# A change to a kernel

A Trainium2 kernel in Tile for eight cores. Each change is traced through the code before it is run; then its result is given, and at the end why.

## The inputs

From the reference program:

~~~python
kernel_name = 'mk_seq_postln_d1_jaxref_r2_810fc7'
_drawn_inputs = setup_float32
def setup_float32(seed: int=0):
    np.random.seed(seed)
    _w = jnp.asarray
    def _L0_attn_setup():
        import jax, jax.numpy as jnp
        import numpy as np
        NUM_HEADS = 16
        key = jax.random.key(0)
        kx, kq, kk, kv = jax.random.split(key, 4)
        N, S, D = (2, 2048, 512)
        scale = 1.0 / np.sqrt(D)
        x = jax.random.normal(kx, (N, S, D), dtype=jnp.float32)
        Wq = jax.random.normal(kq, (D, D), dtype=jnp.float32) * scale
        Wk = jax.random.normal(kk, (D, D), dtype=jnp.float32) * scale
        Wv = jax.random.normal(kv, (D, D), dtype=jnp.float32) * scale
        return {'x': x, 'Wq': Wq, 'Wk': Wk, 'Wv': Wv}
    _L0_attn_in = _L0_attn_setup()
    def _L0_ffn_setup():
        import jax, jax.numpy as jnp
        import numpy as np
        MAX_VAL = 100.0
        key = jax.random.key(0)
        k1, k2, k3 = jax.random.split(key, 3)
        B, S, D_IN, D_OUT = (4, 4096, 512, 512)
        x = jax.random.normal(k1, (B, S, D_IN), dtype=jnp.float32)
        weights = jax.random.normal(k2, (D_OUT, D_IN), dtype=jnp.float32)
        scale = jnp.ones((D_OUT,), dtype=jnp.float32)
        bias = jax.random.normal(k3, (D_OUT,), dtype=jnp.float32)
        return {'x': x, 'weights': weights, 'scale': scale, 'bias': bias}
    _L0_ffn_in = _L0_ffn_setup()
    _d = {'L0_attn_x': _L0_attn_in['x'], 'L0_attn_Wq': _L0_attn_in['Wq'], 'L0_attn_Wk': _L0_attn_in['Wk'], 'L0_attn_Wv': _L0_attn_in['Wv'], 'L0_ffn_weights': _L0_ffn_in['weights'], 'L0_ffn_scale': _L0_ffn_in['scale'], 'L0_ffn_bias': _L0_ffn_in['bias']}
    _x0 = _d['L0_attn_x']
    _d['L0_attn_x'] = jax.random.normal(jax.random.fold_in(jax.random.key(0), 1), (4, 2048, 512), dtype=_x0.dtype)
    del _x0
    return _d
def setup_float32(seed=0):
    import zlib
    import numpy as np
    out = dict(_drawn_inputs(seed))
    spreads = {'L0_ffn_scale': (1.0, 0.2)}
    factors = {}
    for name, (base, spread) in spreads.items():
        noise = np.random.default_rng([zlib.crc32(name.encode()), seed]).standard_normal(out[name].shape)
        drawn = base * np.exp(spread * noise) if base else spread * noise
        out[name] = jnp.asarray(drawn.astype(out[name].dtype))
    for name, factor in factors.items():
        out[name] = (out[name] * factor).astype(out[name].dtype)
    return out
def setup_inputs():
    return {k: jnp.asarray(v).astype(jnp.bfloat16) for k, v in setup_float32(0).items()}
~~~

## The kernel

This version passes the check below.

~~~python
from concourse import mybir, bass
N_CORES = 8
BLOCKS = [(0, 0, 512), (0, 512, 512), (1, 0, 512), (1, 512, 512), (2, 0, 512), (2, 512, 512),
          (3, 0, 512), (3, 512, 256), (3, 768, 256)]
RING = 32
def input_shard_spec():
    return {}
def kernel(tc, ins, outs):
    nc = tc.nc
    bf = mybir.dt.bfloat16
    f32 = mybir.dt.float32
    ACT = mybir.ActivationFunctionType
    ALU = mybir.AluOpType
    ET = mybir.EngineType
    PSUM = bass.MemoryType.PSUM
    x = ins["L0_attn_x"]
    Wq, Wk, Wv = ins["L0_attn_Wq"], ins["L0_attn_Wk"], ins["L0_attn_Wv"]
    Wf, fs, fb = ins["L0_ffn_weights"], ins["L0_ffn_scale"], ins["L0_ffn_bias"]
    out = outs[0]
    out_rows = out[:, :, :].rearrange("n s d -> (n s) d").rearrange("(r t p) d -> t p r d", r=8, p=128)
    scale = 1.0 / (32.0 ** 0.5)
    xf = x[:, :, :].rearrange("n s d -> (n s) d")
    pid = nc.sync.partition_id()
    own = nc.sync.snap(pid * 1024)
    oth = nc.sync.snap((pid // 2) * 2048 + ((pid + 1) % 2) * 1024)
    import contextlib
    with contextlib.ExitStack() as es:
        const = es.enter_context(tc.tile_pool(name="const", bufs=1))
        work = es.enter_context(tc.tile_pool(name="work", bufs=3))
        psS = es.enter_context(tc.tile_pool(name="psS", bufs=1, space=PSUM))
        psO = es.enter_context(tc.tile_pool(name="psO", bufs=1, space=PSUM))
        Wqk = const.tile([128, 8, 512], bf, name="Wqk")
        WqT, WkT = Wqk[:, 0:4, :], Wqk[:, 4:8, :]
        WvT = const.tile([128, 4, 512], bf, name="WvT")
        WfT = const.tile([128, 4, 512], bf, name="WfT")
        xTs = [const.tile([128, 8, 512], bf, name=f"xT{j}") for j in range(2)]
        xT = [xTs[j // 2][:, 4 * (j % 2):4 * (j % 2) + 4, :] for j in range(4)]
        KT = const.tile([128, 4, 2048], bf, name="KT")
        QT = const.tile([128, 4, 1024], bf, name="QT")
        V = const.tile([128, 16, 512], bf, name="V")
        ring = const.tile([128, RING, 512], bf, name="ring")
        xr = const.tile([128, 8, 512], bf, name="xr")
        w0 = [ring[:, 24 + i, :] for i in range(3)]
        scb = const.tile([128, 512], bf, name="scb")
        brow = const.tile([128, 512], bf, name="brow")
        orow = const.tile([128, 128], bf, name="orow")
        ident = const.tile([128, 128], bf, name="ident")
        sel = const.tile([128, 4], bf, name="sel")
        ones = const.tile([128, 32], bf, name="ones")
        mhalf = const.tile([128, 4], f32, name="mhalf")
        nc.scalar.preload_act_table_set("natural_log_exp_and_others")
        nc.sync.dma_start(out=w0[0], in_=Wk[0:128, :])
        nc.sync.dma_start(out=w0[1], in_=Wq[0:128, :])
        nc.sync.dma_start(out=xr[:, 0:4, :], in_=xf[bass.ds(own, 512), :].rearrange("(t p) d -> p t d", p=128))
        nc.sync.dma_start(out=w0[2], in_=Wv[0:128, :])
        def load_wT(dst, src, r0, r1):
            for c in range(4):
                nc.sync.dma_start_transpose(dst[:, c, r0:r1], src[r0:r1, c * 128:(c + 1) * 128])
        def load_xT(ck):
            base = own if ck < 2 else oth
            for c in range(4):
                nc.sync.dma_start_transpose(xT[ck][:, c, :],
                                            xf[bass.ds(base + (ck % 2) * 512, 512), c * 128:(c + 1) * 128])
        load_xT(1)
        load_xT(2)
        load_xT(3)
        load_wT(WqT, Wq, 128, 512)
        load_wT(WkT, Wk, 128, 512)
        load_wT(WvT, Wv, 128, 512)
        load_wT(WfT, Wf, 0, 512)
        nc.sync.dma_start(out=xr[:, 4:8, :], in_=xf[bass.ds(own + 512, 512), :].rearrange("(t p) d -> p t d", p=128))
        warm = const.tile([128, 256], bf, name="warm")
        nc.vector.memset(warm[:], 0.0)
        nc.gpsimd.memset(ident[:], 0.0)
        nc.gpsimd.affine_select(out=ident[:], in_=ident[:], compare_op=ALU.not_equal, fill=1.0,
                                base=0, pattern=[[-1, 128]], channel_multiplier=1)
        nc.vector.memset(ones[:], 1.0)
        nc.vector.memset(mhalf[:], -0.5)
        nc.gpsimd.memset(sel[:], 0.0)
        nc.gpsimd.affine_select(out=sel[:], in_=sel[:], compare_op=ALU.not_equal, fill=1.0,
                                base=0, pattern=[[-32, 4]], channel_multiplier=1)
        nc.vector.memset(brow[:], 0.0)
        nc.vector.memset(orow[:], 0.0)
        nc.vector.memset(orow[0:1, :], 1.0)
        nc.gpsimd.dma_start(out=brow[0:1, :], in_=fb[:].rearrange("(a d) -> a d", a=1))
        nc.gpsimd.dma_start(out=scb[:], in_=fs[:].rearrange("(a d) -> a d", a=1).to_broadcast([128, 512]))
        def misc(shape=(128, 512)):
            return psO.tile(list(shape), f32, name="misc", tag="misc")
        def proj_K(g, ck, ps=None):
            p = ps if ps is not None else misc()
            for c in range(4):
                nc.tensor.matmul(p[:, :], lhsT=WkT[:, c, g * 128:(g + 1) * 128], rhs=xT[ck][:, c, :],
                                 start=(c == 0), stop=(c == 3))
            nc.vector.tensor_copy(KT[:, g, ck * 512:(ck + 1) * 512], p[:, :])
        def proj_Q(g, j, act=False, ps=None):
            p = ps if ps is not None else misc()
            for c in range(4):
                nc.tensor.matmul(p[:, :], lhsT=WqT[:, c, g * 128:(g + 1) * 128], rhs=xT[j][:, c, :],
                                 start=(c == 0), stop=(c == 3))
            if act:
                nc.scalar.copy(QT[:, g, j * 512:(j + 1) * 512], p[:, :])
            else:
                nc.vector.tensor_copy(QT[:, g, j * 512:(j + 1) * 512], p[:, :])
        def proj_V(g, ck):
            p = misc((128, 4, 128))
            for i in range(4):
                for c in range(4):
                    nc.tensor.matmul(p[:, i, :], lhsT=xT[ck][:, c, i * 128:(i + 1) * 128],
                                     rhs=WvT[:, c, g * 128:(g + 1) * 128],
                                     start=(c == 0), stop=(c == 3), skip_group_check=True)
            nc.vector.tensor_copy(V[:, ck * 4:(ck + 1) * 4, g * 128:(g + 1) * 128], p[:])
        def prep_ffn(c):
            t = work.tile([128, 512], bf, name="wsgn", tag="wsgn")
            nc.vector.tensor_scalar(t[:], WfT[:, c, :], scalar1=0.0, scalar2=2.0, op0=ALU.is_ge, op1=ALU.mult)
            nc.vector.scalar_tensor_tensor(WfT[:, c, :], t[:], -1.0, scb[:], op0=ALU.add, op1=ALU.mult)
        units = []
        ustart = []
        for bi, (g, q0, qn) in enumerate(BLOCKS):
            m = 512 // qn
            ustart.append(len(units))
            for kg in range(16 // m):
                for h in range(4):
                    units.append((bi, g, kg, h, q0, qn, m))
        ustart.append(len(units))
        n_units = len(units)
        chunks = []
        s = 0
        sz = 3
        while s < n_units:
            e = min(s + sz, n_units)
            chunks.append((s, e))
            s = e
            sz = 5 - sz
        S_tiles = {}
        pvt = {}
        def emit_S(ci):
            s, e = chunks[ci]
            big = ci % 2 == 0
            t = psS.tile([128, 3 if big else 2, 512], f32, name="SA" if big else "SB", tag="SA" if big else "SB")
            S_tiles[ci] = t
            mm = max(units[u][6] for u in range(s, e))
            for k in range(mm):
                for u in range(s, e):
                    bi, g, kg, h, q0, qn, m = units[u]
                    if k >= m:
                        continue
                    kt = kg * m + k
                    nc.tensor.matmul(t[:, u - s, k * qn:(k + 1) * qn],
                                     lhsT=KT[32 * h:32 * h + 32, g, kt * 128:(kt + 1) * 128],
                                     rhs=QT[32 * h:32 * h + 32, g, q0:q0 + qn],
                                     start=True, stop=True, skip_group_check=True)
        def emit_exp(ci):
            s, e = chunks[ci]
            t = S_tiles.pop(ci)
            a = s
            while a < e:
                b = min(e, (a // RING + 1) * RING)
                nc.scalar.activation(ring[:, a % RING:a % RING + (b - a), :], t[:, a - s:b - s, :], ACT.Exp, scale=scale)
                a = b
        def emit_PV(s, e):
            for u in range(s, e):
                bi, g, kg, h, q0, qn, m = units[u]
                if kg == 0 and h == 0:
                    pvt[bi] = (psO.tile([128, 512], f32, name="pv", tag="pv"),
                                    psO.tile([128, 512], f32, name="sm", tag="sm"))
            mm = max(units[u][6] for u in range(s, e))
            for k in range(mm):
                for u in range(s, e):
                    bi, g, kg, h, q0, qn, m = units[u]
                    if k >= m:
                        continue
                    kt = kg * m + k
                    pv = pvt[bi][0]
                    nc.tensor.matmul(pv[32 * h:32 * h + 32, 0:qn],
                                     lhsT=V[:, kt, g * 128 + h * 32:g * 128 + h * 32 + 32],
                                     rhs=ring[:, u % RING, k * qn:(k + 1) * qn],
                                     start=(kt == 0), stop=(kt == 15), skip_group_check=True)
        def emit_add(o):
            bi, g, kg, h, q0, qn, m = units[o * 8]
            r0 = (o * 8) % RING
            pa = work.tile([128, 2048], bf, name="pa", tag="pa", bufs=2)
            if m == 1:
                nc.vector.tensor_tensor(pa[:].rearrange("p (a b) -> p a b", a=4), ring[:, r0:r0 + 4, :],
                                        ring[:, r0 + 4:r0 + 8, :], op=ALU.add)
            else:
                nc.vector.tensor_tensor(pa[:].rearrange("p (a b) -> p a b", a=8), ring[:, r0:r0 + 8, 0:256],
                                        ring[:, r0:r0 + 8, 256:512], op=ALU.add)
            return pa
        def emit_sum(o, pa):
            bi, g, kg, h, q0, qn, m = units[o * 8]
            sm = pvt[bi][1]
            n_o = (16 // m) * 4 // 8
            oo = o - ustart[bi] // 8
            if m == 1:
                todo = [[pa[:, hh * 512:(hh + 1) * 512] for hh in range(4)]]
            else:
                parts = 256 // qn
                todo = []
                for a in range(2):
                    for k in range(parts):
                        todo.append([pa[:, (a * 4 + hh) * 256 + k * qn:(a * 4 + hh) * 256 + (k + 1) * qn] for hh in range(4)])
            for i, row in enumerate(todo):
                for hh in range(4):
                    nc.tensor.matmul(sm[32 * hh:32 * hh + 32, 0:qn], lhsT=ones[:], rhs=row[hh],
                                     start=(oo == 0 and i == 0), stop=(oo == n_o - 1 and i == len(todo) - 1),
                                     skip_group_check=True)
        def group_evac(bi, g, q0, qn, act=False):
            pv, sm = pvt.pop(bi)
            aT = work.tile([128, 512], bf, name="aT", tag="aT", bufs=2)
            sT = work.tile([128, 512], bf, name="sT", tag="sT", bufs=2)
            nc.vector.tensor_copy(sT[:, 0:qn], sm[:, 0:qn])
            if act:
                nc.scalar.copy(aT[:, 0:qn], pv[:, 0:qn])
            else:
                nc.vector.tensor_copy(aT[:, 0:qn], pv[:, 0:qn])
            return aT, sT
        def group_rows(bi, g, q0, qn, aT, sT, alloc=misc):
            nt = qn // 128
            p = alloc((128, 4, 4))
            for t in range(nt):
                nc.tensor.matmul(p[:, t, :], lhsT=sT[:, t * 128:(t + 1) * 128], rhs=sel[:], start=True, stop=True,
                                 skip_group_check=True)
            rc = work.tile([128, 4, 4], f32, name="rc", tag="rc")
            nc.vector.reciprocal(rc[:, 0:nt, :], p[:, 0:nt, :])
            return rc
        def group_rows2(bi, g, q0, qn, aT, rc, alloc=misc):
            nt = qn // 128
            p = alloc((128, 4, 128))
            for t in range(nt):
                nc.tensor.matmul(p[:, t, :], lhsT=aT[:, t * 128:(t + 1) * 128], rhs=ident[:], start=True, stop=True,
                                 skip_group_check=True)
            t0 = q0 // 128
            an = work.tile([128, 4, 128], f32, name="an", tag="an", bufs=2)
            nc.vector.tensor_tensor(an[:, 0:nt, :].rearrange("p t (h e) -> p t h e", h=4),
                                    p[:, 0:nt, :].rearrange("p t (h e) -> p t h e", h=4),
                                    rc[:, 0:nt, :].unsqueeze(3).to_broadcast([128, nt, 4, 32]), op=ALU.mult)
            eng = nc.vector if g == 3 else nc.gpsimd
            eng.tensor_tensor(out=xr[:, t0:t0 + nt, g * 128:(g + 1) * 128], in0=an[:, 0:nt, :],
                              in1=xr[:, t0:t0 + nt, g * 128:(g + 1) * 128], op=ALU.add)
        def ln_stats(src, tag):
            nt = len(src)
            mv = work.tile([128, 4, 2], f32, name="mv" + tag, tag="mv" + tag)
            for t in range(nt):
                st = work.tile([128, 6], f32, name="st", tag="st")
                nc.vector.bn_stats(st[:], src[t])
                nc.vector.bn_aggr(mv[:, t, :], st[:])
            rs = work.tile([128, 4], f32, name="rs" + tag, tag="rs" + tag)
            nc.gpsimd.tensor_scalar(rs[:, 0:nt], mv[:, 0:nt, 1], scalar1=1e-5, scalar2=None, op0=ALU.add)
            nc.gpsimd.tensor_tensor(out=rs[:, 0:nt], in0=rs[:, 0:nt], in1=mhalf[:, 0:nt], op=ALU.pow)
            return mv, rs
        def ln_apply(dst, src, mv, rs, t):
            nc.vector.tensor_scalar(dst, src, scalar1=mv[:, t, 0:1], scalar2=rs[:, t:t + 1],
                                    op0=ALU.subtract, op1=ALU.mult)
        evs = [xTs[0], xTs[1], Wqk] + [const.tile([128, 8, 512], bf, name=f"ev{t}") for t in range(5)]
        evs = [evs[3], evs[4], evs[5], evs[6], evs[7], evs[0], evs[1], evs[2]]
        hb = {}
        hT = {}
        h2 = {}
        l1 = {}
        l2 = {}
        def ln1_stats(t):
            l1[t] = ln_stats([xr[:, t, :]], "a")
        def ln1_apply(t):
            hb[t] = work.tile([128, 512], bf, name="hb", tag="hb", bufs=4)
            ln_apply(hb[t][:], xr[:, t, :], *l1.pop(t), 0)
        def h_tr(t, alloc=misc, act=False):
            p = alloc((128, 4, 128))
            for c in range(4):
                nc.tensor.matmul(p[:, c, :], lhsT=hb[t][:, c * 128:(c + 1) * 128], rhs=ident[:], start=True, stop=True,
                                 skip_group_check=True)
            hT[t] = work.tile([128, 4, 128], bf, name="hT", tag="hT", bufs=2)
            if act:
                nc.scalar.copy(hT[t][:], p[:, :, :])
            else:
                nc.vector.tensor_copy(hT[t][:], p[:, :, :])
        def ffn(t, alloc=misc):
            p = alloc((128, 512))
            for c in range(4):
                nc.tensor.matmul(p[:, :], lhsT=hT[t][:, c, :], rhs=WfT[:, c, :], start=(c == 0), stop=False)
            nc.tensor.matmul(p[:, :], lhsT=orow[:], rhs=brow[:], start=False, stop=True)
            y = work.tile([128, 512], f32, name="y", tag="y", bufs=2)
            nc.vector.tensor_scalar(y[:], p[:, :], scalar1=100.0, scalar2=-100.0, op0=ALU.min, op1=ALU.max)
            h2[t] = work.tile([128, 512], f32, name="h2", tag="h2", bufs=3)
            nc.vector.tensor_tensor(out=h2[t][:], in0=y[:], in1=hb[t][:], op=ALU.add)
            l2[t] = ln_stats([h2[t][:]], "b")
        ccs = {}
        def open_cc():
            cm = tc.collective(replica_groups=[list(range(8))], shared_outs=[e[:] for e in evs], sems=8)
            ccs["cc"] = es.enter_context(cm)
        def send(t):
            cc = ccs["cc"]
            fo = work.tile([128, 512], bf, name="fo", tag="fo", bufs=3)
            ln_apply(fo[:], h2[t][:], *l2.pop(t), 0)
            inc = cc.remote_dma_broadcast_einops(evs[t][:], fo[:], remote_sem=cc.sems[t], repeat="R p f -> S p R f")
            cc.wait_inc(cc.sems[t], inc, acquire=[evs[t][:]])
            nc.sync.dma_start(out=out_rows[t], in_=evs[t][:])
        fill = []
        def at(it, fn):
            fill.append((it, len(fill), fn))
        def run_fill(it, n=100):
            fill.sort(key=lambda z: (z[0], z[1]))
            while fill and n and fill[0][0] <= it:
                fill.pop(0)[2]()
                n -= 1
        def bank(i):
            if i < 3:
                return psS.tile([128, 3, 512], f32, name="SA", tag="SA")
            return psS.tile([128, 2, 512], f32, name="SB", tag="SB")
        with tc.manual_schedule(engines={ET.PE, ET.Activation, ET.DVE}):
            def po(tag):
                return psO.tile([128, 512], f32, name=tag, tag=tag)
            wm = po("misc")
            for i in range(22):
                nc.tensor.matmul(wm[:, 0:256], lhsT=warm[:, 0:128], rhs=warm[:, 0:256], start=True, stop=True,
                                 skip_group_check=True)
            def tr4(ps, srcs):
                for i, sr in enumerate(srcs):
                    nc.tensor.matmul(ps[:, i * 128:(i + 1) * 128], lhsT=sr, rhs=ident[:],
                                     start=True, stop=True, skip_group_check=True)
            def as4(ps):
                return ps.rearrange("p (c d) -> p c d", c=4)
            p = po("pv")
            tr4(p, [w0[0][:, c * 128:(c + 1) * 128] for c in range(4)])
            nc.vector.tensor_copy(WkT[:, :, 0:128], as4(p[:]))
            p = po("sm")
            tr4(p, [w0[1][:, c * 128:(c + 1) * 128] for c in range(4)])
            nc.scalar.copy(WqT[:, :, 0:128], as4(p[:]))
            spots = [bank(0)[:, 0, :], bank(3)[:, 0, :], po("misc"), po("pv")]
            for c in range(4):
                tr4(spots[c], [xr[:, t, c * 128:(c + 1) * 128] for t in range(4)])
                if c % 2 == 0:
                    nc.vector.tensor_copy(xT[0][:, c, :], spots[c][:, :])
                else:
                    nc.scalar.copy(xT[0][:, c, :], spots[c][:, :])
            proj_K(0, 0, ps=po("sm"))
            proj_Q(0, 0, act=True, ps=bank(3)[:, 0, :])
            def wv0():
                m0 = misc()
                tr4(m0, [w0[2][:, c * 128:(c + 1) * 128] for c in range(4)])
                nc.vector.tensor_copy(WvT[:, :, 0:128], as4(m0[:]))
            at(0, wv0)
            at(0, lambda: proj_V(0, 0))
            for i, fn in enumerate([lambda: proj_K(0, 1), lambda: proj_V(0, 1), lambda: proj_K(0, 2),
                                    lambda: proj_V(0, 2), lambda: proj_K(0, 3), lambda: proj_V(0, 3),
                                    lambda: proj_Q(0, 1)]):
                at([1, 3, 4, 6, 7, 9, 11][i], fn)
            for g in range(1, 4):
                b = int(ustart[2 * g] / 5)
                at(b - 6, lambda g=g: proj_Q(g, 0))
                at(b - 4, lambda g=g: proj_K(g, 0))
                at(b - 2, lambda g=g: proj_V(g, 0))
                at(b + 0, lambda g=g: proj_K(g, 1))
                at(b + 2, lambda g=g: proj_V(g, 1))
                at(b + 4, lambda g=g: proj_K(g, 2))
                at(b + 5, lambda g=g: proj_V(g, 2))
                at(b + 7, lambda g=g: proj_K(g, 3))
                at(b + 9, lambda g=g: proj_V(g, 3))
                at(b + 11, lambda g=g: proj_Q(g, 1))
            for c in range(4):
                at(40 + 2 * c, lambda c=c: prep_ffn(c))
            at(92, open_cc)
            def tail(st):
                run_fill(10 ** 9)
                g, q0, qn = BLOCKS[-1]
                cnt = [0]
                def alloc(shape):
                    cnt[0] += 1
                    tg = ["pv", "sm", "misc", "SA", "SB"][cnt[0] % 5]
                    if tg == "SA":
                        p = bank(0)[:, 0, :]
                    elif tg == "SB":
                        p = bank(3)[:, 0, :]
                    else:
                        p = po(tg)
                    if len(shape) == 3:
                        n = shape[1] * shape[2]
                        return p[:, 0:n].rearrange("p (a b) -> p a b", a=shape[1])
                    return p
                rc = group_rows(0, g, q0, qn, st["a"], st["s"], alloc)
                group_rows2(0, g, q0, qn, st["a"], rc, alloc)
                ts = list(range(q0 // 128, (q0 + qn) // 128))
                for fn in (ln1_stats, ln1_apply, lambda t: h_tr(t, alloc, True), lambda t: ffn(t, alloc), send):
                    for t in ts:
                        fn(t)
            n_it = (len(chunks) + 1) // 2
            next_pv = 0
            gi = 0
            pas = []
            it = 0
            while gi < len(BLOCKS) or fill:
                if 2 * it < len(chunks):
                    emit_S(2 * it)
                    emit_exp(2 * it)
                run_fill(it)
                if 2 * it + 1 < len(chunks):
                    emit_S(2 * it + 1)
                    emit_exp(2 * it + 1)
                if it > 0 and gi < len(BLOCKS):
                    for o in pas:
                        emit_sum(*o)
                    pas = []
                    if next_pv == ustart[gi + 1]:
                        g, q0, qn = BLOCKS[gi]
                        st = {}
                        st["a"], st["s"] = group_evac(gi, g, q0, qn, act=gi == len(BLOCKS) - 1)
                        def r1(bi=gi, g=g, q0=q0, qn=qn, st=st):
                            st["r"] = group_rows(bi, g, q0, qn, st["a"], st["s"])
                        def r2(bi=gi, g=g, q0=q0, qn=qn, st=st):
                            group_rows2(bi, g, q0, qn, st["a"], st["r"])
                        if gi == len(BLOCKS) - 1:
                            gi += 1
                            tail(st)
                            break
                        at(it + 1, r1)
                        at(it + 2, r2)
                        if g == 3:
                            t0, nt = q0 // 128, qn // 128
                            for t in range(nt):
                                b = it + 2 + 2 * t
                                at(b, lambda t=t0 + t: ln1_stats(t))
                                at(b + 1, lambda t=t0 + t: ln1_apply(t))
                                at(b + 2, lambda t=t0 + t: h_tr(t))
                                at(b + 3, lambda t=t0 + t: ffn(t))
                                at(b + 4, lambda t=t0 + t: send(t))
                        gi += 1
                    else:
                        avail = chunks[min(2 * it - 1, len(chunks) - 1)][1]
                        e = min(avail // 4 * 4, ustart[gi + 1])
                        if e > next_pv:
                            emit_PV(next_pv, e)
                        for o in range(next_pv // 8, e // 8):
                            pas.append((o, emit_add(o)))
                        next_pv = e
                it += 1
~~~

## The check

Each version is built for the chip and then run in the instruction-level simulator with its race detector on. The run must end, and the outputs must be finite and agree with the reference within bounds. A version can fail by a data race, a semaphore race, a deadlock, NaN or inf, wrong values, a read of memory that it has not written, or a refusal by the build. The simulator fills memory that was never written with NaN and refuses most reads of bytes that still belong to an earlier tile. Tile gives a tile its slot at its first write; tiles of one tag take their slots in the order in which the code first writes them, while other ready work may be reordered; a deadlock over slots is found when the kernel is built.

## Change 1, to the kernel above

~~~diff
--- before.py
+++ after.py
@@ -1,7 +1,7 @@
 from concourse import mybir, bass
 N_CORES = 8
-BLOCKS = [(0, 0, 512), (0, 512, 512), (1, 0, 512), (1, 512, 512), (2, 0, 512), (2, 512, 512),
-          (3, 0, 512), (3, 512, 256), (3, 768, 256)]
+BLOCKS = [(0, 0, 512), (0, 512, 512), (1, 0, 512), (1, 512, 512), (2, 0, 512), (3, 0, 512),
+          (2, 512, 512), (3, 512, 256), (3, 768, 256)]
 RING = 32
 def input_shard_spec():
     return {}
@@ -86,12 +86,18 @@
         nc.gpsimd.dma_start(out=scb[:], in_=fs[:].rearrange("(a d) -> a d", a=1).to_broadcast([128, 512]))
         def misc(shape=(128, 512)):
             return psO.tile(list(shape), f32, name="misc", tag="misc")
+        late = []
+        def later(fn):
+            late.append(fn)
+        def run_late():
+            while late:
+                late.pop(0)()
         def proj_K(g, ck, ps=None):
             p = ps if ps is not None else misc()
             for c in range(4):
                 nc.tensor.matmul(p[:, :], lhsT=WkT[:, c, g * 128:(g + 1) * 128], rhs=xT[ck][:, c, :],
                                  start=(c == 0), stop=(c == 3))
-            nc.vector.tensor_copy(KT[:, g, ck * 512:(ck + 1) * 512], p[:, :])
+            later(lambda: nc.vector.tensor_copy(KT[:, g, ck * 512:(ck + 1) * 512], p[:, :]))
         def proj_Q(g, j, act=False, ps=None):
             p = ps if ps is not None else misc()
             for c in range(4):
@@ -100,7 +106,7 @@
             if act:
                 nc.scalar.copy(QT[:, g, j * 512:(j + 1) * 512], p[:, :])
             else:
-                nc.vector.tensor_copy(QT[:, g, j * 512:(j + 1) * 512], p[:, :])
+                later(lambda: nc.vector.tensor_copy(QT[:, g, j * 512:(j + 1) * 512], p[:, :]))
         def proj_V(g, ck):
             p = misc((128, 4, 128))
             for i in range(4):
@@ -108,7 +114,7 @@
                     nc.tensor.matmul(p[:, i, :], lhsT=xT[ck][:, c, i * 128:(i + 1) * 128],
                                      rhs=WvT[:, c, g * 128:(g + 1) * 128],
                                      start=(c == 0), stop=(c == 3), skip_group_check=True)
-            nc.vector.tensor_copy(V[:, ck * 4:(ck + 1) * 4, g * 128:(g + 1) * 128], p[:])
+            later(lambda: nc.vector.tensor_copy(V[:, ck * 4:(ck + 1) * 4, g * 128:(g + 1) * 128], p[:]))
         def prep_ffn(c):
             t = work.tile([128, 512], bf, name="wsgn", tag="wsgn")
             nc.vector.tensor_scalar(t[:], WfT[:, c, :], scalar1=0.0, scalar2=2.0, op0=ALU.is_ge, op1=ALU.mult)
@@ -221,7 +227,7 @@
                 nc.tensor.matmul(p[:, t, :], lhsT=sT[:, t * 128:(t + 1) * 128], rhs=sel[:], start=True, stop=True,
                                  skip_group_check=True)
             rc = work.tile([128, 4, 4], f32, name="rc", tag="rc")
-            nc.vector.reciprocal(rc[:, 0:nt, :], p[:, 0:nt, :])
+            later(lambda: nc.vector.reciprocal(rc[:, 0:nt, :], p[:, 0:nt, :]))
             return rc
         def group_rows2(bi, g, q0, qn, aT, rc, alloc=misc):
             nt = qn // 128
@@ -230,13 +236,15 @@
                 nc.tensor.matmul(p[:, t, :], lhsT=aT[:, t * 128:(t + 1) * 128], rhs=ident[:], start=True, stop=True,
                                  skip_group_check=True)
             t0 = q0 // 128
-            an = work.tile([128, 4, 128], f32, name="an", tag="an", bufs=2)
-            nc.vector.tensor_tensor(an[:, 0:nt, :].rearrange("p t (h e) -> p t h e", h=4),
-                                    p[:, 0:nt, :].rearrange("p t (h e) -> p t h e", h=4),
-                                    rc[:, 0:nt, :].unsqueeze(3).to_broadcast([128, nt, 4, 32]), op=ALU.mult)
-            eng = nc.vector if g == 3 else nc.gpsimd
-            eng.tensor_tensor(out=xr[:, t0:t0 + nt, g * 128:(g + 1) * 128], in0=an[:, 0:nt, :],
-                              in1=xr[:, t0:t0 + nt, g * 128:(g + 1) * 128], op=ALU.add)
+            def fin():
+                an = work.tile([128, 4, 128], f32, name="an", tag="an", bufs=2)
+                nc.vector.tensor_tensor(an[:, 0:nt, :].rearrange("p t (h e) -> p t h e", h=4),
+                                        p[:, 0:nt, :].rearrange("p t (h e) -> p t h e", h=4),
+                                        rc[:, 0:nt, :].unsqueeze(3).to_broadcast([128, nt, 4, 32]), op=ALU.mult)
+                eng = nc.vector if bi == len(BLOCKS) - 1 else nc.gpsimd
+                eng.tensor_tensor(out=xr[:, t0:t0 + nt, g * 128:(g + 1) * 128], in0=an[:, 0:nt, :],
+                                  in1=xr[:, t0:t0 + nt, g * 128:(g + 1) * 128], op=ALU.add)
+            later(fin)
         def ln_stats(src, tag):
             nt = len(src)
             mv = work.tile([128, 4, 2], f32, name="mv" + tag, tag="mv" + tag)
@@ -248,8 +256,8 @@
             nc.gpsimd.tensor_scalar(rs[:, 0:nt], mv[:, 0:nt, 1], scalar1=1e-5, scalar2=None, op0=ALU.add)
             nc.gpsimd.tensor_tensor(out=rs[:, 0:nt], in0=rs[:, 0:nt], in1=mhalf[:, 0:nt], op=ALU.pow)
             return mv, rs
-        def ln_apply(dst, src, mv, rs, t):
-            nc.vector.tensor_scalar(dst, src, scalar1=mv[:, t, 0:1], scalar2=rs[:, t:t + 1],
+        def ln_apply(dst, src, mv, rs, t, eng):
+            eng.tensor_scalar(dst, src, scalar1=mv[:, t, 0:1], scalar2=rs[:, t:t + 1],
                                     op0=ALU.subtract, op1=ALU.mult)
         evs = [xTs[0], xTs[1], Wqk] + [const.tile([128, 8, 512], bf, name=f"ev{t}") for t in range(5)]
         evs = [evs[3], evs[4], evs[5], evs[6], evs[7], evs[0], evs[1], evs[2]]
@@ -260,9 +268,9 @@
         l2 = {}
         def ln1_stats(t):
             l1[t] = ln_stats([xr[:, t, :]], "a")
-        def ln1_apply(t):
+        def ln1_apply(t, eng):
             hb[t] = work.tile([128, 512], bf, name="hb", tag="hb", bufs=4)
-            ln_apply(hb[t][:], xr[:, t, :], *l1.pop(t), 0)
+            ln_apply(hb[t][:], xr[:, t, :], *l1.pop(t), 0, eng)
         def h_tr(t, alloc=misc, act=False):
             p = alloc((128, 4, 128))
             for c in range(4):
@@ -272,25 +280,28 @@
             if act:
                 nc.scalar.copy(hT[t][:], p[:, :, :])
             else:
-                nc.vector.tensor_copy(hT[t][:], p[:, :, :])
-        def ffn(t, alloc=misc):
+                later(lambda: nc.vector.tensor_copy(hT[t][:], p[:, :, :]))
+        def ffn(t, alloc=misc, eng=None):
             p = alloc((128, 512))
             for c in range(4):
                 nc.tensor.matmul(p[:, :], lhsT=hT[t][:, c, :], rhs=WfT[:, c, :], start=(c == 0), stop=False)
             nc.tensor.matmul(p[:, :], lhsT=orow[:], rhs=brow[:], start=False, stop=True)
-            y = work.tile([128, 512], f32, name="y", tag="y", bufs=2)
-            nc.vector.tensor_scalar(y[:], p[:, :], scalar1=100.0, scalar2=-100.0, op0=ALU.min, op1=ALU.max)
-            h2[t] = work.tile([128, 512], f32, name="h2", tag="h2", bufs=3)
-            nc.vector.tensor_tensor(out=h2[t][:], in0=y[:], in1=hb[t][:], op=ALU.add)
+            def fin():
+                y = work.tile([128, 512], f32, name="y", tag="y", bufs=2)
+                nc.vector.tensor_scalar(y[:], p[:, :], scalar1=100.0, scalar2=-100.0, op0=ALU.min, op1=ALU.max)
+                h2[t] = work.tile([128, 512], f32, name="h2", tag="h2", bufs=3)
+                (eng or nc.gpsimd).tensor_tensor(out=h2[t][:], in0=y[:], in1=hb[t][:], op=ALU.add)
+            later(fin)
+        def ln2_stats(t):
             l2[t] = ln_stats([h2[t][:]], "b")
         ccs = {}
         def open_cc():
             cm = tc.collective(replica_groups=[list(range(8))], shared_outs=[e[:] for e in evs], sems=8)
             ccs["cc"] = es.enter_context(cm)
-        def send(t):
+        def send(t, eng):
             cc = ccs["cc"]
             fo = work.tile([128, 512], bf, name="fo", tag="fo", bufs=3)
-            ln_apply(fo[:], h2[t][:], *l2.pop(t), 0)
+            ln_apply(fo[:], h2[t][:], *l2.pop(t), 0, eng)
             inc = cc.remote_dma_broadcast_einops(evs[t][:], fo[:], remote_sem=cc.sems[t], repeat="R p f -> S p R f")
             cc.wait_inc(cc.sems[t], inc, acquire=[evs[t][:]])
             nc.sync.dma_start(out=out_rows[t], in_=evs[t][:])
@@ -333,6 +344,7 @@
                 else:
                     nc.scalar.copy(xT[0][:, c, :], spots[c][:, :])
             proj_K(0, 0, ps=po("sm"))
+            run_late()
             proj_Q(0, 0, act=True, ps=bank(3)[:, 0, :])
             def wv0():
                 m0 = misc()
@@ -344,23 +356,28 @@
                                     lambda: proj_V(0, 2), lambda: proj_K(0, 3), lambda: proj_V(0, 3),
                                     lambda: proj_Q(0, 1)]):
                 at([1, 3, 4, 6, 7, 9, 11][i], fn)
+            first = {1: 2, 2: 4, 3: 5}
+            second = {1: 3, 2: 6, 3: 7}
+            order = []
             for g in range(1, 4):
-                b = int(ustart[2 * g] / 5)
-                at(b - 6, lambda g=g: proj_Q(g, 0))
-                at(b - 4, lambda g=g: proj_K(g, 0))
-                at(b - 2, lambda g=g: proj_V(g, 0))
-                at(b + 0, lambda g=g: proj_K(g, 1))
-                at(b + 2, lambda g=g: proj_V(g, 1))
-                at(b + 4, lambda g=g: proj_K(g, 2))
-                at(b + 5, lambda g=g: proj_V(g, 2))
-                at(b + 7, lambda g=g: proj_K(g, 3))
-                at(b + 9, lambda g=g: proj_V(g, 3))
-                at(b + 11, lambda g=g: proj_Q(g, 1))
-            for c in range(4):
-                at(40 + 2 * c, lambda c=c: prep_ffn(c))
-            at(92, open_cc)
+                u0 = ustart[first[g]]
+                order.append((u0 / 5 - 3, lambda g=g: proj_Q(g, 0)))
+                order.append((min(ustart[second[g]] / 5 - 3, 72), lambda g=g: proj_Q(g, 1)))
+                for ck in range(4):
+                    order.append(((u0 + 16 * ck) / 5 - 2.5, lambda g=g, ck=ck: proj_K(g, ck)))
+                    order.append(((u0 + 16 * ck) / 5 - 1.5, lambda g=g, ck=ck: proj_V(g, ck)))
+            order.sort(key=lambda z: z[0])
+            slot = 10.0 ** 9
+            for dl, fn in reversed(order):
+                slot = min(slot - 1.5, dl)
+                at(int(slot), fn)
+            for c in range(4):
+                at(66 + 2 * c, lambda c=c: later(lambda: prep_ffn(c)))
+            at(78, open_cc)
             def tail(st):
-                run_fill(10 ** 9)
+                while fill:
+                    run_fill(fill[0][0])
+                    run_late()
                 g, q0, qn = BLOCKS[-1]
                 cnt = [0]
                 def alloc(shape):
@@ -376,12 +393,17 @@
                         n = shape[1] * shape[2]
                         return p[:, 0:n].rearrange("p (a b) -> p a b", a=shape[1])
                     return p
-                rc = group_rows(0, g, q0, qn, st["a"], st["s"], alloc)
-                group_rows2(0, g, q0, qn, st["a"], rc, alloc)
+                bi = len(BLOCKS) - 1
+                rc = group_rows(bi, g, q0, qn, st["a"], st["s"], alloc)
+                run_late()
+                group_rows2(bi, g, q0, qn, st["a"], rc, alloc)
+                run_late()
                 ts = list(range(q0 // 128, (q0 + qn) // 128))
-                for fn in (ln1_stats, ln1_apply, lambda t: h_tr(t, alloc, True), lambda t: ffn(t, alloc), send):
+                for fn in (ln1_stats, lambda t: ln1_apply(t, nc.vector), lambda t: h_tr(t, alloc, True),
+                           lambda t: ffn(t, alloc, nc.vector), ln2_stats, lambda t: send(t, nc.vector)):
                     for t in ts:
                         fn(t)
+                        run_late()
             n_it = (len(chunks) + 1) // 2
             next_pv = 0
             gi = 0
@@ -415,13 +437,13 @@
                         at(it + 2, r2)
                         if g == 3:
                             t0, nt = q0 // 128, qn // 128
+                            step = 4 if nt == 4 else 1
                             for t in range(nt):
-                                b = it + 2 + 2 * t
-                                at(b, lambda t=t0 + t: ln1_stats(t))
-                                at(b + 1, lambda t=t0 + t: ln1_apply(t))
+                                b = it + 3 + step * t
+                                at(b, lambda t=t0 + t: later(lambda: (ln1_stats(t), ln1_apply(t, nc.gpsimd))))
                                 at(b + 2, lambda t=t0 + t: h_tr(t))
                                 at(b + 3, lambda t=t0 + t: ffn(t))
-                                at(b + 4, lambda t=t0 + t: send(t))
+                                at(b + 4, lambda t=t0 + t: later(lambda: (ln2_stats(t), send(t, nc.gpsimd))))
                         gi += 1
                     else:
                         avail = chunks[min(2 * it - 1, len(chunks) - 1)][1]
@@ -431,4 +453,5 @@
                         for o in range(next_pv // 8, e // 8):
                             pas.append((o, emit_add(o)))
                         next_pv = e
+                run_late()
                 it += 1
~~~

### Trace

1. Hunks in order.
 - `BLOCKS`: (3,0,512) becomes block 5 and (2,512,512) block 6.
 - `later`/`run_late`: a list of deferred closures.
 - `proj_K`, `proj_Q`, `proj_V`: DVE copies out of tag `misc` (one PSUM slot) into KT, QT, V are deferred.
 - `group_rows`, `group_rows2`: the reciprocal and the normalise/add are deferred; the xr add moves to GpSimd except in the last block.
 - `ln_apply`, `ln1_apply`, `send`: engine argument. `h_tr`, `ffn`: evacuation deferred; h2 add on GpSimd; `ln2_stats` split off.
 - Start: `run_late()` after `proj_K(0, 0)`. Projections placed by a backward pass; `prep_ffn` at 66 to 72; `open_cc` at 78.
 - `tail`: late work drained between stages. Main loop: LN steps re-spaced, `run_late()` before `it += 1`.

2. Unit counts. Blocks 0 to 6 have 64 units, 7 and 8 have 32: ustart = 0, 64, 128, 192, 256, 320, 384, 448, 480, 512. Iteration `it` issues S/exp for units 5it to 5it+4. PV reaches `chunks[2*it-1][1] // 4 * 4` = floor4(5it). A block's evacuation comes one iteration after its last PV: 14, 27, 40, 53, 65, 78, 91, 97, 104.

3. Projection slots, by running `slot = min(slot - 1.5, dl)` backwards. V33 72, Q31 70, Q21 69, K33 67, V32 66, K32 64, V31 63, K31 61, V30 60, K30 58, Q30 57. Then V23 55, K23 54, V22 52, K22 51, V21 49, K21 48, V20 46, K20 45, Q20 43. Then Q11 35, V13 33, K13 32, V12 30, K12 29, V11 27, K11 25, V10 24, K10 22, Q10 21. No two share an iteration.

4. Does a deferred copy come after its first reader? A copy issued in iteration n lands at that iteration's end, so the reader must be in n+1 or later.
 - Group 0: K(0,1) at 1, unit 16 at 3; K(0,2) at 4, unit 32 at 6; K(0,3) at 7, unit 48 at 9. V(0,0) at 0, first PV at 1; V(0,1) at 3, PV of units 16 to 19 at 4; V(0,2) at 6, PV at 8; V(0,3) at 9, PV at 11. Q(0,1) at 11, unit 64 at 12.
 - Group 1: Q10 21 and K10 22, unit 128 at 25; K11 25, unit 144 at 28; V10 24, PV at 28; K13 32, unit 176 at 35; V13 33, PV at 36; Q11 35, unit 192 at 38.
 - Group 2: K20 45, unit 256 at 51; K23 54, unit 304 at 60; V23 55, PV at 61; Q21 69, unit 384 at 76.
 - Group 3: K30 58, unit 320 at 64; K33 67, unit 368 at 73; V33 72, PV at 74; Q31 70, unit 448 at 89.
 KT for the first scores is written by the `run_late()` after `proj_K(0, 0)`. No read precedes its write.

5. Can two `misc` tiles be open in one iteration? `at(it + 1, r1)` and `at(it + 2, r2)` give r1/r2 at 15/16, 28/29, 41/42, 54/55, 66/67, 79/80, 92/93, 98/99. Against step 3: K12 with r2 at 29, K23 with r1 at 54, V23 with r2 at 55, V32 with r1 at 66, K33 with r2 at 67. LN of block 5 (b = 81, 85, 89, 93): h_tr at 83, 87, 91, 95, ffn at 84, 88, 92, 96, so ffn(2) meets r1 at 92. Block 7 (b = 100, 101): ffn(4) meets h_tr(5) at 103. So seven iterations put tile B's first matmul before tile A's evacuation in the code.

6. Is that a cycle? PE waits at B's matmul for A's evacuation, on DVE at the end of the same iteration. A cycle needs DVE work ahead of that evacuation that waits for PE work behind B. Two candidates exist: `group_evac`'s copy of `sm`, which waits for `emit_sum` issued after `run_fill`, and `emit_add` waiting for a `pa` slot.
 - Evacuation iterations 14, 27, 40, 53, 65, 78, 91, 97, 104 hold at most one misc user: V11 at 27, h_tr(2) at 91, ffn(5) at 104. No B is present.
 - `pa`, bufs=2: at 29 add 17 needs pa15, whose sum was issued at 27. At 54 add 32 needs pa30, long summed; at 55 add 33 needs pa31, summed at 53. At 66 add 40 needs pa38, summed by 64; at 67 there is no add. At 92 add 56 needs pa54; at 103 add 63 needs pa61. All were summed in an earlier iteration.
 The adds' ring data comes from exps of earlier iterations, whose scores are ahead on PE. The late list keeps the order of the matmuls, so A is evacuated before B. Per-engine order therefore has no cycle. What the manual schedule does if it placed engines in one global order is not printed.

7. New GpSimd operands. `an`, `xr`, `y`, `hb`, `h2`, `mv`, `rs`, `fo` are all SBUF; the PSUM reads (`rc` reciprocal, `an` multiply, `y` clip, hT copy) stay on DVE or ScalarE. The Trainium skill's PSUM page forbids GpSimd any PSUM operand; none is given one. The tensor_scalar takes f32 per-partition pointers, starting at partition 0 like the data.

8. xr and row completeness. Rows t 0 to 3 need blocks 0, 2, 4, 5; r2 of block 5 is at 80 and ln1(0) at 81. Rows 4, 5 need 1, 3, 6, 7: r2 at 93 and 99, ln1 at 100. Rows 6, 7 are in the tail after `group_rows2` and `run_late()`. GpSimd adds and DVE stats meet through tracked tile accesses.

9. LN dictionary timing: hb[t] is made late at b, h_tr at b+2; hT is written late at b+2, ffn at b+3; h2[t] exists late at b+3, send at b+4. hb with bufs=4: hb[5] reuses hb[1], last read by the add of 88. h2 and fo have three slots, and hT's two suffice for rows 4 and 5.

10. Does iteration 104 lose the order? It queues send(4) and ffn(5), then evacuates and enters `tail` before any `run_late`. There `fill` still holds send(5) at 105; `run_fill(fill[0][0])` appends it behind ffn(5). `run_late()` then makes h2[5] before `ln2_stats(5)`. Allocations follow as sm, misc, SA, SB, pv, sm, each after its prior reader was issued.

11. `open_cc` at 78 shares xTs and Wqk. The last projection matmul is V33 at 72, so no later code reads them as inputs. The first send is at 85. `prep_ffn` ends at 72 and the first ffn is at 84. The collective's internals are not printed.

12. Does the block reorder break boundaries? Units 448 and 480 remain multiples of 8, so `emit_add` never mixes m values. The exp overwrites ring entries 32 units back, and PV lags by under 15 units.

13. Weighing. The riskiest new access is B's matmul into the single `misc` slot at 29, 54, 55, 66, 67, 92 and 103; `for o in pas: emit_sum(*o)` and the evac placement keep it from closing a cycle, because no double use meets an evacuation. The remaining risk is a build-time slot deadlock. The forecast is a pass.

Verdict before the run: it passes the check (chance of passing: 69 in 100).

### Result

The version passed the check.

## Why change 1 passed

A near version failed with a data race:

~~~text
concourse.bass_interp.WorkerRaceCondition: Worker process crashed during simulation: 1 (exit code 1), 2 (exit code 1), 3 (exit code 1), 4 (exit code 1), 5 (exit code 1), 6 (exit code 1), 7 (exit code 1), 8 (exit code 1)
Worker 1 raised bass_rust.RaceCondition: Multi-core race on xT0_111: prior op issued by core 0, current op issued by core 7 (detected on core 0)
WRITE(xT0_111) without proper synchronization with prior op READ(xT0_111) which is core 0 PE instruction #3048, but this WRITE is only synchronized with core 0 PE instructions through #2684.
[cut]
~~~

From that version to this one:

~~~diff
--- before.py
+++ after.py
@@ -363,5 +363,5 @@
                 u0 = ustart[first[g]]
                 order.append((u0 / 5 - 3, lambda g=g: proj_Q(g, 0)))
-                order.append((ustart[second[g]] / 5 - 3, lambda g=g: proj_Q(g, 1)))
+                order.append((min(ustart[second[g]] / 5 - 3, 72), lambda g=g: proj_Q(g, 1)))
                 for ck in range(4):
                     order.append(((u0 + 16 * ck) / 5 - 2.5, lambda g=g, ck=ck: proj_K(g, ck)))
~~~

Several receive buffers are reused inputs: `shared_outs=[e[:] for e in evs]` includes `xTs[0]`, which is `evs[5]`. Peers push into it at `send(5)`, while `xT[1]`, half of the same tile, feeds `proj_Q(3, 1)`. This was the weakest place.

In the near version that projection's deadline is `ustart[7]`/5 - 3 = 86.6, so slot 86, eight iterations after `at(78, open_cc)`. The message names core 7's write to `xT0_111` against a read by core 0's PE, #3048, with ordering only through #2684. Counted from the code with two PE instructions per matmul (the weight load and the matmul), #3048 is the last matmul of that projection, the 1524th. In the same count #2684 is the 1342nd, the last matmul of `proj_Q(2, 1)`, which that version places at 73. That is the last PE read of a shared buffer before the opening, so peers were ordered behind the reads issued before the opening and not behind the later one. `cc.wait_inc` cannot help: it orders the receiver's later accesses of the acquired buffer, not a peer's write after an earlier read.

`min(ustart[second[g]] / 5 - 3, 72)` moves the deadline to 72. The backward pass then gives slot 70, and the last projection, V(3, 3), is at 72. All projection reads of `xTs` and `Wqk` are then issued before the opening.

Rule, from message and code: the last local read of a shared buffer's old contents must precede the opening of the collective, unless the peers' writes are otherwise properly synchronized with that read. The passing kernel had `proj_Q(3, 1)` at 76 + 11 = 87 and opened at 92.

On a chip. No chip run of this version is shown, and a pass in the simulator leaves that open.

The trace in hindsight. Step 11 decided it: "The last projection matmul is V33 at 72" against the opening at 78. Step 13 ranked the single `misc` slot as riskiest instead; the near run points to the shared buffers.

Step 4, "V23 55, PV at 61": the PV end is exclusive, floor4(305) = 304, so unit 304 is first used at 62. Likewise "V33 72, PV at 74" should be 75. Both err on the cautious side.

Step 12, "PV lags by under 15 units": at iteration 54 the exps reach 275 with PV at 256, a lag of 19, still below 32.

Step 6 left the scheduler's order open and step 11 the collective's internals. The pass settles, for the simulator, the doubt about deadlock and about the shared inputs.

To carry over. When a change moves work or opens a collective earlier, list every buffer in `shared_outs` and check that the last local read of its old contents, at its computed schedule slot, is issued before the collective opens.
